# Edge-value scatter rebuilt as two f32r matmuls, with the attention prologue reordered on the scalar, tensor and vector engines

A Trainium2 kernel in raw Bass, reviewed for correctness before it was run.

## The reference

~~~python
import numpy as np
import jax
import jax.numpy as jnp
def _softmax(x, axis=-1):
    return jax.nn.softmax(x, axis=axis)
def _gelu(x):
    return jax.nn.gelu(x, approximate=True)
def _silu(x):
    return jax.nn.silu(x)
def _sigmoid(x):
    return jax.nn.sigmoid(x)
def _layernorm(x, axis=-1, eps=1e-05):
    m = jnp.mean(x, axis=axis, keepdims=True)
    v = jnp.var(x, axis=axis, keepdims=True)
    return (x - m) / jnp.sqrt(v + eps)
def _scatter_add(tgt, idx, src, axis=0):
    return tgt.at[idx].add(src)
def _segment_sum(src, seg, n):
    return jax.ops.segment_sum(src, seg, n)
kernel_name = 'mk_adj_resnorm_d1_adj_r2_92b42a'
def setup_inputs(seed: int=0):
    np.random.seed(seed)
    _w = jnp.asarray
    def _rec_inputs():
        import jax
        import jax.numpy as jnp
        _gk = jax.random.key(seed)
        x = -0.000125 + 0.9999 * jax.random.normal(jax.random.fold_in(_gk, 1), (32, 256, 128), jnp.float32)
        _a = jax.random.bernoulli(jax.random.fold_in(_gk, 2), 0.0625, (256, 256))
        _a = jnp.logical_or(_a, jnp.swapaxes(_a, -1, -2))
        _a = jnp.logical_or(_a, jnp.eye(256, dtype=bool))
        _af = _a.astype(jnp.float32)
        _af = _af * jax.random.uniform(jax.random.fold_in(_gk, 3), (256, 256), jnp.float32, 0.05, 0.999837)
        adj = _af
        return (x, adj)
    x, adj = _rec_inputs()
    def _L0_gnn_setup():
        import jax, jax.numpy as jnp
        import numpy as np
        NEG = -9000000000000000.0
        key = jax.random.key(seed)
        k1, k2, k3, k4 = jax.random.split(key, 4)
        B, N, F_in, F_out, MAX_E = (8192, 16, 128, 128, 128)
        inp = jax.random.normal(k1, (B, N, F_in), dtype=jnp.float32)
        adj = jax.random.uniform(k2, (N, N), dtype=jnp.float32)
        limit = 1.414 * np.sqrt(6.0 / (F_in + F_out))
        W = jax.random.uniform(k3, (2, F_in, F_out), dtype=jnp.float32, minval=-limit, maxval=limit)
        e = jnp.ones((1, MAX_E), dtype=jnp.float32)
        stdv = 1.0 / np.sqrt(F_out)
        bias = jax.random.uniform(k4, (F_out,), dtype=jnp.float32, minval=-stdv, maxval=stdv)
        return {'input': inp, 'adj': adj, 'W': W, 'e': e, 'bias': bias}
    _L0_gnn_all = _L0_gnn_setup()
    _L0_gnn_in = {k: v for k, v in _L0_gnn_all.items() if k in ('W', 'e', 'bias')}
    del _L0_gnn_all
    return {'x': x, 'adj': adj, 'L0_gnn_W': _L0_gnn_in['W'], 'L0_gnn_e': _L0_gnn_in['e'], 'L0_gnn_bias': _L0_gnn_in['bias']}
def reference(x, adj, L0_gnn_W, L0_gnn_e, L0_gnn_bias):
    import jax
    import jax.numpy as jnp
    def _L0_gnn_ref(input, adj, W, e, bias):
        import jax, jax.numpy as jnp
        import numpy as np
        NEG = -9000000000000000.0
        h0 = jnp.einsum('bnf,fg->bng', input, W[0])
        h1 = jnp.einsum('bnf,fg->bng', input, W[1])
        m = adj > 0
        idx = jnp.cumsum(m.reshape(-1).astype(jnp.int32)) - 1
        vals = e[0][idx].reshape(adj.shape)
        A = jnp.where(m, vals, jnp.float32(NEG))
        A = jax.nn.softmax(A, axis=1)
        M = jnp.eye(adj.shape[0], dtype=A.dtype)
        out = jnp.einsum('ij,bjg->big', A * M, h0) + jnp.einsum('ij,bjg->big', A * (1.0 - M), h1)
        return out + bias[None, None, :]
    x = _layernorm(x + _L0_gnn_ref(x, adj, L0_gnn_W, L0_gnn_e, L0_gnn_bias), axis=-1)
    return x
_drawn_inputs = setup_inputs
def setup_inputs(seed=0):
    import zlib
    import numpy as np
    out = dict(_drawn_inputs(seed))
    spreads = {'L0_gnn_e': (1.0, 0.6)}
    factors = {}
    for name, (base, spread) in spreads.items():
        noise = np.random.default_rng([zlib.crc32(name.encode()), seed]).standard_normal(out[name].shape)
        drawn = base * np.exp(spread * noise) if base else spread * noise
        out[name] = jnp.asarray(drawn.astype(out[name].dtype))
    for name, factor in factors.items():
        out[name] = (out[name] * factor).astype(out[name].dtype)
    return out
~~~

## The kernel before

This version passed the check below.

~~~python
import concourse.bass as bass
from concourse import mybir
from contextlib import ExitStack
fp32 = mybir.dt.float32
bf16 = mybir.dt.bfloat16
f32r = mybir.dt.float32r
ALU = mybir.AluOpType
ACT = mybir.ActivationFunctionType
AX = mybir.AxisListType
P = 128
NEG = 9000000000000000.0
EPS = 1e-5
RING = 4
def gnn_resnorm_kernel(nc, x, adj, W, e, bias, out):
    B, N, F = x.shape
    T = N // P
    GB = 2
    NG = B // GB
    ROUNDS = NG // RING
    C = GB * F
    GC = T * C
    E = e.shape[1]
    CAP = 200
    x_v = x.rearrange("(n b) (p t) f -> n p b t f", b=GB, t=T)
    out_v = out.rearrange("(n b) (p t) f -> n p b t f", b=GB, t=T)
    ctx = ExitStack()
    with ctx:
        def sb(name, shape, dt=fp32):
            return ctx.enter_context(nc.sbuf_tensor(name, shape, dt))
        def ps(name, shape, dt=fp32):
            return ctx.enter_context(nc.psum_tensor(name, shape, dt))
        def sem(name):
            return ctx.enter_context(nc.semaphore(name))
        ident = sb("ident", [P, P])
        ident_b = sb("ident_b", [P, P], bf16)
        ones = sb("ones", [P, P])
        before = sb("before", [P, P])
        rank_row = sb("rank_row", [P, E])
        rank1_col = sb("rank1_col", [P, 1])
        eps_col = sb("eps_col", [P, 1])
        w_sb = sb("w_sb", [P, 2, F])
        w_diff = sb("w_diff", [P, F])
        bias_sb = sb("bias_sb", [P, 1, F])
        e_col = sb("e_col", [P, 1])
        e_last = sb("e_last", [P, 1])
        adj_sb = sb("adj_sb", [P, T * N])
        mask = sb("mask", [P, T * N])
        count = sb("count", [P, T * N])
        local = sb("local", [P, T * N], bf16)
        first = sb("first", [P, 1])
        first_b = sb("first_b", [P, 1], bf16)
        end = sb("end", [P, 1])
        thr = sb("thr", [P, 1])
        begun = sb("begun", [P, E])
        owner_t = sb("owner_t", [P, E], bf16)
        owner = sb("owner", [P, P])
        want = sb("want", [P, 1])
        placed = sb("placed", [P, T * N])
        late = sb("late", [P, T * N])
        off_edge = sb("off_edge", [P, T * N])
        neg_logit = sb("neg_logit", [P, T, N])
        neg_max = sb("neg_max", [P, T])
        ex = sb("ex", [P, T, N])
        rowsum = sb("rowsum", [P, T])
        rinv = sb("rinv", [P, T])
        diag_m = sb("diag_m", [P, T, P])
        diag_row = sb("diag_row", [P, T, P])
        at_hi = sb("at_hi", [P, T, T, P], f32r)
        at_lo = sb("at_lo", [P, T, T, P], f32r)
        xs = [sb(f"xs{k}", [P, GB, T, F]) for k in range(RING)]
        xb = sb("xb", [P, NG, GB, T, F])
        ys = [sb(f"ys{k}", [P, GB, T, F]) for k in range(RING)]
        xt = [sb(f"xt{k}", [P, GB, T, P]) for k in range(RING)]
        h_hi = [sb(f"h_hi{k}", [P, T, GB, F], f32r) for k in range(RING)]
        h_lo = [sb(f"h_lo{k}", [P, T, GB, F], f32r) for k in range(RING)]
        zs = [sb(f"zs{k}", [P, GB, T, P]) for k in range(2)]
        ts = [sb(f"ts{k}", [P, T, GB, F]) for k in range(RING)]
        stats = [sb(f"stats{k}", [P, T * GB, 6]) for k in range(2)]
        mv = [sb(f"mv{k}", [P, T * GB, 2]) for k in range(2)]
        std = [sb(f"std{k}", [P, T * GB]) for k in range(2)]
        rstd = [sb(f"rstd{k}", [P, T * GB]) for k in range(2)]
        shift = [sb(f"shift{k}", [P, T * GB]) for k in range(2)]
        ps_x = [ps(f"ps_x{k}", [P, GB, T, P]) for k in range(2)]
        ps_h = [ps(f"ps_h{k}", [P, T, GB, F]) for k in range(2)]
        ps_o = [ps(f"ps_o{k}", [P, T, GB, F]) for k in range(2)]
        ps_a = ps("ps_a", [P, T * N])
        ps_b = ps("ps_b", [P, T * N])
        owner_ps = ps_b[:, P:P + P // 2].bitcast(bf16)
        x_in = [sem(f"x_in{k}") for k in range(RING)]
        y_stored = [sem(f"y_stored{k}") for k in range(RING)]
        adj_in, w_in, bias_in, e_in = sem("adj_in"), sem("w_in"), sem("bias_in"), sem("e_in")
        zeroed, consts, w_diff_ok = sem("zeroed"), sem("consts"), sem("w_diff_ok")
        mask_ok, count_ok, local_ok = sem("mask_ok"), sem("count_ok"), sem("local_ok")
        first_ps_ok, first_ok, thr_ok = sem("first_ps_ok"), sem("first_ok"), sem("thr_ok")
        begun_ok, owner_t_ok, owner_ps_ok = sem("begun_ok"), sem("owner_t_ok"), sem("owner_ps_ok")
        owner_ok, want_ok, placed_ok, sparse_ok = sem("owner_ok"), sem("want_ok"), sem("placed_ok"), sem("sparse_ok")
        e_neg_ok, off_edge_ok, late_ok, logit_ok = sem("e_neg_ok"), sem("off_edge_ok"), sem("late_ok"), sem("logit_ok")
        max_ok, exp_ok, rinv_ok = sem("max_ok"), sem("exp_ok"), sem("rinv_ok")
        diag_ok, diag_ps_ok, diag_row_ok = sem("diag_ok"), sem("diag_ps_ok"), sem("diag_row_ok")
        at_ps_ok, at_hi_ok, at_lo_ok = sem("at_ps_ok"), sem("at_hi_ok"), sem("at_lo_ok")
        xt_done, xt_ready = sem("xt_done"), sem("xt_ready")
        h_done, h_hi_ok, h_lo_ok = sem("h_done"), sem("h_hi_ok"), sem("h_lo_ok")
        biased, z_ready, mixed, summed = sem("biased"), sem("z_ready"), sem("mixed"), sem("summed")
        bn_done, var_ok, std_ok, rstd_ok, shift_ok = sem("bn_done"), sem("var_ok"), sem("std_ok"), sem("rstd_ok"), sem("shift_ok")
        normed_s, normed_v = sem("normed_s"), sem("normed_v")
        block = ctx.enter_context(nc.Block())
        def wait_count(eng, signal, count):
            if not isinstance(count, int) or count > 0:
                eng.wait_ge(signal, count)
        MIX, SUM, ROOT, NORM = 4, 5, 6, 7
        SCALE, BIAS = 3, 0
        PEEL = 2
        @block.sync
        def _(sp):
            def load(g, k):
                wait_count(sp, xt_done, g - RING + 1)
                wait_count(sp, biased, g - RING + 1)
                sp.dma_start(xs[k][:, :, :, :], x_v[g]).then_inc(x_in[k], 16)
            def store(g, k):
                sp.wait_ge(normed_s, g + 1)
                sp.wait_ge(normed_v, g + 1)
                sp.dma_start(out_v[g], ys[k][:, :, :, :]).then_inc(y_stored[k], 16)
            sp.dma_start(adj_sb[:, :], adj.rearrange("(p t) j -> p (t j)", t=T)).then_inc(adj_in, 16)
            for g in range(1, RING):
                load(g, g)
            for k in range(RING):
                sp.sem_inc(y_stored[k], 16)
            for g in range(RING, 2 * RING):
                load(g, g % RING)
            with sp.Fori(1, ROUNDS - 1) as r:
                g = r * RING
                for k in range(RING):
                    load(g + (RING + k), k)
                    store(g + (k - RING), k)
            for g in range(NG - 2 * RING, NG):
                store(g, g % RING)
            for k in range(RING):
                sp.wait_ge(y_stored[k], 16 * ROUNDS + 16)
        @block.gpsimd
        def _(pool):
            pool.memset(ident[:, :], 0.0).then_inc(zeroed, 1)
            pool.memset(before[:, :], 0.0).then_inc(zeroed, 1)
            pool.wait_ge(zeroed, 2)
            pool.affine_select(out=ident[:, :], in_=ident[:, :], compare_op=ALU.not_equal, fill=1.0,
                               base=0, pattern=[[-1, P]], channel_multiplier=1).then_inc(consts, 1)
            pool.affine_select(out=before[:, :], in_=before[:, :], compare_op=ALU.is_ge, fill=1.0,
                               base=0, pattern=[[-1, P]], channel_multiplier=1).then_inc(consts, 1)
            pool.iota(rank_row[:, :], pattern=[[1, E]], base=0, channel_multiplier=0,
                      allow_small_or_imprecise_dtypes=True).then_inc(consts, 1)
            pool.iota(rank1_col[:, :], pattern=[[1, 1]], base=1, channel_multiplier=1,
                      allow_small_or_imprecise_dtypes=True).then_inc(consts, 1)
            pool.wait_ge(consts, 1)
            pool.tensor_copy(ident_b[:, :], ident[:, :]).then_inc(consts, 1)
            pool.memset(ones[:, :], 1.0).then_inc(consts, 1)
            pool.memset(eps_col[:, :], EPS).then_inc(consts, 1)
            pool.wait_ge(w_in, 16)
            pool.tensor_tensor(w_diff[:, :], w_sb[:, 0, :], w_sb[:, 1, :], ALU.subtract).then_inc(w_diff_ok, 1)
            def add_bias(g, k, rounds):
                pool.wait_ge(x_in[k], rounds * 16 + 16)
                pool.tensor_tensor(xb[:, g, :, :, :].rearrange("p b t f -> p (b t) f"),
                                   xs[k][:, :, :, :].rearrange("p b t f -> p (b t) f"),
                                   bias_sb[:, :, :].broadcast_to([P, GB * T, F]), ALU.add).then_inc(biased, 1)
            def scale_by_diagonal(g, k):
                pool.wait_ge(xt_ready, g + 1)
                wait_count(pool, mixed, g - 1)
                pool.tensor_tensor(zs[k % 2][:, :, :, :].rearrange("p b t n -> p b (t n)"),
                                   xt[k][:, :, :, :].rearrange("p b t n -> p b (t n)"),
                                   diag_row[:, :, :].rearrange("p t n -> p (t n)").unsqueeze(1).broadcast_to([P, GB, T * P]),
                                   ALU.mult).then_inc(z_ready, 1)
            pool.wait_ge(bias_in, 16)
            for g in range(RING):
                add_bias(g, g, 0)
            pool.wait_ge(diag_row_ok, 1)
            for s in range(RING - 1, RING + BIAS):
                scale_by_diagonal(s - SCALE, (s - SCALE) % RING)
            with pool.Fori(1, ROUNDS) as r:
                g = r * RING
                for k in range(RING):
                    scale_by_diagonal(g + (k + BIAS - SCALE), (k + BIAS - SCALE) % RING)
                    add_bias(g + k, k, r)
            for s in range(NG + BIAS, NG + SCALE):
                scale_by_diagonal(s - SCALE, (s - SCALE) % RING)
        @block.scalar
        def _(act):
            act.dma_start(xs[0][:, :, :, :], x_v[0]).then_inc(x_in[0], 16)
            act.dma_start(w_sb[:, :, :], W.rearrange("w f g -> f w g")).then_inc(w_in, 16)
            act.dma_start(bias_sb[:, 0, :], bias.rearrange("(a f) -> a f", a=1).broadcast_to([P, F])).then_inc(bias_in, 16)
            act.dma_start(e_col[:, :], e.rearrange("a k -> k a")).then_inc(e_in, 16)
            act.dma_start(e_last[:, :], e[0:1, E - 1:E].broadcast_to([P, 1])).then_inc(e_in, 16)
            def copy_xt(g, k):
                act.wait_ge(xt_done, g + 1)
                wait_count(act, h_done, g - RING + 1)
                wait_count(act, z_ready, g - RING + 1)
                act.activation(xt[k][:, :, :, :], ps_x[k % 2][:, :, :, :], ACT.Copy).then_inc(xt_ready, 1)
            def copy_h_hi(g, k):
                act.wait_ge(h_done, g + 1)
                wait_count(act, mixed, g - RING + 1)
                act.activation(h_hi[k][:, :, :, :], ps_h[k % 2][:, :, :, :], ACT.Copy).then_inc(h_hi_ok, 1)
            def deviation(g, k):
                act.wait_ge(var_ok, g + 1)
                wait_count(act, rstd_ok, g - 1)
                act.activation(std[k % 2][:, :], mv[k % 2][:, :, 1], ACT.Sqrt,
                               bias=eps_col[:, :], scale=1.0).then_inc(std_ok, 1)
            def normalise(g, k, rounds):
                act.wait_ge(shift_ok, g + 1)
                act.wait_ge(y_stored[k], rounds * 16 + 16)
                for t in range(T - 1):
                    for b in range(GB):
                        j = t * GB + b
                        ins = act.activation(ys[k][:, b, t, :], ts[k][:, t, b, :], ACT.Identity,
                                             bias=shift[k % 2][:, j:j + 1], scale=rstd[k % 2][:, j:j + 1])
                ins.then_inc(normed_s, 1)
            for g in range(3):
                copy_xt(g, g)
            copy_h_hi(0, 0)
            act.wait_ge(max_ok, 1)
            for t in range(T):
                act.activation(ex[:, t, :], neg_logit[:, t, :], ACT.Exp, bias=neg_max[:, t:t + 1], scale=-1.0,
                               accum_out=rowsum[:, t:t + 1]).then_inc(exp_ok, 1)
            copy_xt(3, 3)
            copy_h_hi(1, 1)
            act.wait_ge(at_ps_ok, 1)
            act.activation(at_hi[:, :, :, :].rearrange("p s t n -> p (s t n)"), ps_a[:, :], ACT.Copy).then_inc(at_hi_ok, 1)
            act.wait_ge(diag_ps_ok, 1)
            act.activation(diag_row[:, :, :].rearrange("p t n -> p (t n)"), ps_b[:, 0:T * P], ACT.Copy).then_inc(diag_row_ok, 1)
            copy_h_hi(2, 2)
            act.wait_ge(consts, 7)
            def step(s, k, rounds):
                if not isinstance(s, int) or ROOT <= s < NG + ROOT:
                    deviation(s - ROOT, (k - ROOT) % RING)
                if not isinstance(s, int) or s < NG:
                    copy_xt(s, k)
                if not isinstance(s, int) or s <= NG:
                    copy_h_hi(s - 1, (k - 1) % RING)
                if not isinstance(s, int) or s >= NORM:
                    normalise(s - NORM, (k - NORM) % RING, rounds)
            for s in range(RING, PEEL * RING):
                step(s, s % RING, (s - NORM) // RING)
            with act.Fori(PEEL, ROUNDS) as r:
                for k in range(RING):
                    step(r * RING + k, k, r + (k - NORM) // RING)
            for s in range(NG, NG + NORM):
                step(s, s % RING, (s - NORM) // RING)
        @block.tensor
        def _(pe):
            def transposes(g, k, rounds):
                pe.wait_ge(x_in[k], rounds * 16 + 16)
                wait_count(pe, xt_ready, g - 1)
                for b in range(GB):
                    for t in range(T):
                        ins = pe.transpose(ps_x[k % 2][:, b, t, :], xs[k][:, b, t, :], ident[:, :])
                ins.then_inc(xt_done, 1)
            def h_products(g, k):
                pe.wait_ge(xt_ready, g + 1)
                wait_count(pe, h_lo_ok, g - 1)
                for b in range(GB):
                    for t in range(T):
                        ins = pe.matmul(ps_h[k % 2][:, t, b, :], xt[k][:, b, t, :], w_sb[:, 1, :], start=True, stop=True)
                ins.then_inc(h_done, 1)
            def mix(g, k):
                pe.wait_ge(h_lo_ok, g + 1)
                wait_count(pe, summed, g - 1)
                for t in range(T):
                    for s in range(T):
                        for n, (a, h) in enumerate(((at_hi, h_hi), (at_hi, h_lo), (at_lo, h_hi))):
                            pe.matmul(ps_o[k % 2][:, t, :, :], a[:, s, t, :], h[k][:, s, :, :],
                                      start=(t == 0 and s == 0 and n == 0), stop=False, skip_group_check=True)
                pe.wait_ge(z_ready, g + 1)
                for b in range(GB):
                    for t in range(T):
                        ins = pe.matmul(ps_o[k % 2][:, t, b, :], zs[k % 2][:, b, t, :], w_diff[:, :],
                                        start=False, stop=True, skip_group_check=True)
                ins.then_inc(mixed, 1)
            pe.wait_ge(consts, 1)
            transposes(0, 0, 0)
            pe.wait_ge(consts, 6)
            pe.wait_ge(count_ok, 1)
            pe.matmul(ps_a[:, 0:1], before[:, :], count[:, T * N - 1:T * N], start=True, stop=True).then_inc(first_ps_ok, 1)
            transposes(1, 1, 0)
            pe.wait_ge(owner_t_ok, 1)
            pe.transpose(owner_ps, owner_t[:, :], ident_b[:, :]).then_inc(owner_ps_ok, 1)
            pe.wait_ge(first_ok, 3)
            pe.matmul(ps_b[:, 0:1], owner_t[:, :], first_b[:, :], start=True, stop=True).then_inc(owner_ps_ok, 1)
            pe.wait_ge(local_ok, 1)
            pe.matmul(ps_a[:, :], owner_t[:, :], local[:, :], start=True, stop=True).then_inc(owner_ps_ok, 1)
            transposes(2, 2, 0)
            pe.wait_ge(owner_ok, 1)
            pe.wait_ge(placed_ok, 1)
            pe.matmul(ps_b[:, :], owner[:, :], placed[:, :], start=True, stop=True).then_inc(sparse_ok, 1)
            pe.wait_ge(w_in, 16)
            h_products(0, 0)
            transposes(3, 3, 0)
            h_products(1, 1)
            pe.wait_ge(exp_ok, T)
            for s in range(T):
                for t in range(T):
                    ins = pe.transpose(ps_a[:, (s * T + t) * P:(s * T + t + 1) * P], ex[:, t, s:N:T], ident[:, :])
            ins.then_inc(at_ps_ok, 1)
            pe.wait_ge(diag_ok, T)
            pe.matmul(ps_b[:, 0:T * P], ones[:, :], diag_m[:, :, :], start=True, stop=True).then_inc(diag_ps_ok, 1)
            h_products(2, 2)
            pe.wait_ge(w_diff_ok, 1)
            for s in range(RING, PEEL * RING):
                transposes(s, s % RING, 1)
                h_products(s - 1, (s - 1) % RING)
                if s == RING:
                    pe.wait_ge(at_hi_ok, 1)
                    pe.wait_ge(at_lo_ok, 1)
                mix(s - MIX, (s - MIX) % RING)
            with pe.Fori(PEEL, ROUNDS) as r:
                g = r * RING
                for k in range(RING):
                    transposes(g + k, k, r)
                    h_products(g + (k - 1), (k - 1) % RING)
                    mix(g + (k - MIX), (k - MIX) % RING)
            h_products(NG - 1, RING - 1)
            for g in range(NG - MIX, NG):
                mix(g, g % RING)
        @block.vector
        def _(dve):
            dve.wait_ge(adj_in, 16)
            dve.tensor_scalar(mask[:, :], adj_sb[:, :], 0.0, None, ALU.is_gt).then_inc(mask_ok, 1)
            dve.wait_ge(mask_ok, 1)
            dve.tensor_tensor_scan(count[:, :], mask[:, :], mask[:, :], 0.0, ALU.add, ALU.max).then_inc(count_ok, 1)
            dve.wait_ge(count_ok, 1)
            dve.scalar_tensor_tensor(local[:, :], count[:, :], float(CAP), mask[:, :], ALU.min, ALU.mult).then_inc(local_ok, 1)
            dve.wait_ge(first_ps_ok, 1)
            dve.tensor_copy(first[:, :], ps_a[:, 0:1]).then_inc(first_ok, 1)
            dve.wait_ge(first_ok, 1)
            dve.tensor_tensor(end[:, :], first[:, :], count[:, T * N - 1:T * N], ALU.add).then_inc(first_ok, 1)
            dve.tensor_scalar(begun[:, :], rank_row[:, :], first[:, :], None, ALU.is_ge).then_inc(begun_ok, 1)
            dve.tensor_copy(first_b[:, :], first[:, :]).then_inc(first_ok, 1)
            dve.tensor_scalar(thr[:, :], first[:, :], -1.0, float(E), ALU.mult, ALU.add).then_inc(thr_ok, 1)
            dve.wait_ge(first_ok, 3)
            dve.wait_ge(begun_ok, 1)
            dve.scalar_tensor_tensor(owner_t[:, :], rank_row[:, :], end[:, :], begun[:, :], ALU.is_lt, ALU.mult).then_inc(owner_t_ok, 1)
            dve.wait_ge(e_in, 32)
            dve.tensor_scalar(e_col[:, :], e_col[:, :], -1.0, None, ALU.mult).then_inc(e_neg_ok, 1)
            dve.tensor_scalar(e_last[:, :], e_last[:, :], -1.0, None, ALU.mult).then_inc(e_neg_ok, 1)
            dve.tensor_scalar(off_edge[:, :], mask[:, :], -NEG, NEG, ALU.mult, ALU.add).then_inc(off_edge_ok, 1)
            dve.wait_ge(thr_ok, 1)
            dve.wait_ge(e_neg_ok, 2)
            dve.scalar_tensor_tensor(late[:, :], count[:, :], thr[:, :], mask[:, :], ALU.is_gt, ALU.mult).then_inc(late_ok, 1)
            dve.wait_ge(late_ok, 1)
            dve.wait_ge(off_edge_ok, 1)
            dve.scalar_tensor_tensor(late[:, :], late[:, :], e_last[:, :], off_edge[:, :], ALU.mult, ALU.add).then_inc(late_ok, 1)
            dve.wait_ge(owner_ps_ok, 3)
            dve.tensor_tensor(want[:, :], rank1_col[:, :], ps_b[:, 0:1], ALU.subtract).then_inc(want_ok, 1)
            dve.tensor_copy(owner[:, :], owner_ps).then_inc(owner_ok, 1)
            dve.wait_ge(want_ok, 1)
            dve.tensor_scalar(placed[:, :], ps_a[:, :], want[:, :], e_col[:, :], ALU.is_equal, ALU.mult).then_inc(placed_ok, 1)
            dve.wait_ge(late_ok, 2)
            dve.wait_ge(sparse_ok, 1)
            dve.tensor_tensor(neg_logit[:, :, :].rearrange("p t n -> p (t n)"), ps_b[:, :], late[:, :], ALU.add).then_inc(logit_ok, 1)
            dve.wait_ge(logit_ok, 1)
            dve.tensor_reduce(neg_max[:, :], neg_logit[:, :, :], AX.X, ALU.min).then_inc(max_ok, 1)
            def split_h_lo(g, k):
                dve.wait_ge(h_hi_ok, g + 1)
                wait_count(dve, mixed, g - RING + 1)
                dve.tensor_tensor(h_lo[k][:, :, :, :], ps_h[k % 2][:, :, :, :], h_hi[k][:, :, :, :].bitcast(fp32),
                                  ALU.subtract).then_inc(h_lo_ok, 1)
            def add_residual(g, k):
                dve.wait_ge(mixed, g + 1)
                dve.wait_ge(biased, g + 1)
                wait_count(dve, normed_s, g - RING + 1)
                for t in range(T):
                    ins = dve.scalar_tensor_tensor(ts[k][:, t, :, :], ps_o[k % 2][:, t, :, :], rinv[:, t:t + 1],
                                                   xb[:, g, :, t, :], ALU.mult, ALU.add)
                ins.then_inc(summed, 1)
            def statistics(g, k):
                dve.wait_ge(summed, g + 1)
                for t in range(T):
                    for b in range(GB):
                        ins = dve.bn_stats(stats[k % 2][:, t * GB + b, :], ts[k][:, t, b, :])
                ins.then_inc(bn_done, 1)
            def invert(g, k):
                dve.wait_ge(std_ok, g + 1)
                wait_count(dve, normed_s, g - 1)
                dve.reciprocal(rstd[k % 2][:, :], std[k % 2][:, :]).then_inc(rstd_ok, 1)
            def aggregate(g, k):
                for j in range(T * GB):
                    ins = dve.bn_aggr(mv[k % 2][:, j, :], stats[k % 2][:, j, :])
                ins.then_inc(var_ok, 1)
            def shifts(g, k):
                dve.wait_ge(rstd_ok, g + 1)
                dve.scalar_tensor_tensor(shift[k % 2][:, :], mv[k % 2][:, :, 0], -1.0, rstd[k % 2][:, :],
                                         ALU.mult, ALU.mult).then_inc(shift_ok, 1)
            def normalise(g, k, rounds):
                dve.wait_ge(y_stored[k], rounds * 16 + 16)
                t = T - 1
                for b in range(GB):
                    j = t * GB + b
                    ins = dve.tensor_scalar(ys[k][:, b, t, :], ts[k][:, t, b, :], mv[k % 2][:, j, 0:1],
                                            rstd[k % 2][:, j:j + 1], ALU.subtract, ALU.mult)
                ins.then_inc(normed_v, 1)
            split_h_lo(0, 0)
            dve.wait_ge(exp_ok, T)
            for t in range(T):
                dve.tensor_tensor(diag_m[:, t, :], ex[:, t, t:N:T], ident[:, :], ALU.mult).then_inc(diag_ok, 1)
            dve.reciprocal(rinv[:, :], rowsum[:, :]).then_inc(rinv_ok, 1)
            dve.wait_ge(at_hi_ok, 1)
            dve.tensor_tensor(at_lo[:, :, :, :].rearrange("p s t n -> p (s t n)"), ps_a[:, :],
                              at_hi[:, :, :, :].rearrange("p s t n -> p (s t n)").bitcast(fp32),
                              ALU.subtract).then_inc(at_lo_ok, 1)
            split_h_lo(1, 1)
            split_h_lo(2, 2)
            dve.wait_ge(rinv_ok, 1)
            def step(s, k, rounds):
                looped = not isinstance(s, int)
                if looped or SUM <= s < NG + SUM:
                    add_residual(s - SUM, (k - SUM) % RING)
                    statistics(s - SUM, (k - SUM) % RING)
                    dve.wait_ge(bn_done, s - SUM + 1)
                if looped or ROOT <= s < NG + ROOT:
                    invert(s - ROOT, (k - ROOT) % RING)
                if looped or SUM <= s < NG + SUM:
                    aggregate(s - SUM, (k - SUM) % RING)
                if looped or ROOT <= s < NG + ROOT:
                    shifts(s - ROOT, (k - ROOT) % RING)
                    normalise(s - ROOT, (k - ROOT) % RING, rounds)
                if looped or s <= NG:
                    split_h_lo(s - 1, (k - 1) % RING)
            for s in range(RING, PEEL * RING):
                step(s, s % RING, (s - ROOT) // RING)
            with dve.Fori(PEEL, ROUNDS) as r:
                for k in range(RING):
                    step(r * RING + k, k, r + (k - ROOT) // RING)
            for s in range(NG, NG + ROOT):
                step(s, s % RING, (s - ROOT) // RING)
_INS = ['x', 'adj', 'L0_gnn_W', 'L0_gnn_e', 'L0_gnn_bias']
_OUTS = [((32, 256, 128), 'float32')]
def kernel(**inputs):
    import numpy as _np
    import concourse.bacc as _bacc
    from concourse import mybir as _mybir
    from concourse.bass_utils import run_bass_kernel_spmd as _run
    nc = _bacc.Bacc("TRN2", target_bir_lowering=False, num_devices=1)
    arrays, args = {}, []
    for name in _INS:
        a = _np.ascontiguousarray(inputs[name])
        arrays[f"in_{name}_dram"] = a
        args.append(nc.dram_tensor(f"in_{name}_dram", a.shape, _mybir.dt.from_np(a.dtype), kind="ExternalInput").ap())
    for i, (shape, dtype) in enumerate(_OUTS):
        dt = _mybir.dt.from_np(_np.dtype(dtype))
        args.append(nc.dram_tensor(f"out_{i}_dram", shape, dt, kind="ExternalOutput").ap())
    gnn_resnorm_kernel(nc, *args)
    r = _run(nc, [arrays], core_ids=[0])
    got = tuple(r.results[0][f"out_{i}_dram"] for i in range(len(_OUTS)))
    return got[0]
~~~

## The change

The change shortens the serial prologue that builds the attention matrix. The value of each edge is folded into the owner matrix as a high and a low f32r part, so one fp32 matmul becomes two f32r matmuls accumulating in `ps_b`, with a 0/1 `placed` as the moving operand. The small `e` loads are issued ahead of the weight loads. Work on the first `h` groups is moved behind the softmax steps, so that logits, exponentials and transposes come earlier on every engine.

~~~diff
--- before.py
+++ after.py
@@ -52,11 +52,14 @@
         end = sb("end", [P, 1])
         thr = sb("thr", [P, 1])
         begun = sb("begun", [P, E])
         owner_t = sb("owner_t", [P, E], bf16)
-        owner = sb("owner", [P, P])
+        e_hi = sb("e_hi", [P, 1], f32r)
+        e_lo = sb("e_lo", [P, 1])
+        owner_hi = sb("owner_hi", [P, P], f32r)
+        owner_lo = sb("owner_lo", [P, P], f32r)
         want = sb("want", [P, 1])
-        placed = sb("placed", [P, T * N])
+        placed = sb("placed", [P, T * N], f32r)
         late = sb("late", [P, T * N])
         off_edge = sb("off_edge", [P, T * N])
         neg_logit = sb("neg_logit", [P, T, N])
         neg_max = sb("neg_max", [P, T])
@@ -182,12 +185,12 @@
                 scale_by_diagonal(s - SCALE, (s - SCALE) % RING)
         @block.scalar
         def _(act):
             act.dma_start(xs[0][:, :, :, :], x_v[0]).then_inc(x_in[0], 16)
+            act.dma_start(e_col[:, :], e.rearrange("a k -> k a")).then_inc(e_in, 16)
+            act.dma_start(e_last[:, :], e[0:1, E - 1:E].broadcast_to([P, 1])).then_inc(e_in, 16)
             act.dma_start(w_sb[:, :, :], W.rearrange("w f g -> f w g")).then_inc(w_in, 16)
             act.dma_start(bias_sb[:, 0, :], bias.rearrange("(a f) -> a f", a=1).broadcast_to([P, F])).then_inc(bias_in, 16)
-            act.dma_start(e_col[:, :], e.rearrange("a k -> k a")).then_inc(e_in, 16)
-            act.dma_start(e_last[:, :], e[0:1, E - 1:E].broadcast_to([P, 1])).then_inc(e_in, 16)
             def copy_xt(g, k):
                 act.wait_ge(xt_done, g + 1)
                 wait_count(act, h_done, g - RING + 1)
                 wait_count(act, z_ready, g - RING + 1)
@@ -211,19 +214,19 @@
                                              bias=shift[k % 2][:, j:j + 1], scale=rstd[k % 2][:, j:j + 1])
                 ins.then_inc(normed_s, 1)
             for g in range(3):
                 copy_xt(g, g)
-            copy_h_hi(0, 0)
             act.wait_ge(max_ok, 1)
             for t in range(T):
                 act.activation(ex[:, t, :], neg_logit[:, t, :], ACT.Exp, bias=neg_max[:, t:t + 1], scale=-1.0,
                                accum_out=rowsum[:, t:t + 1]).then_inc(exp_ok, 1)
+            copy_h_hi(0, 0)
             copy_xt(3, 3)
-            copy_h_hi(1, 1)
             act.wait_ge(at_ps_ok, 1)
             act.activation(at_hi[:, :, :, :].rearrange("p s t n -> p (s t n)"), ps_a[:, :], ACT.Copy).then_inc(at_hi_ok, 1)
             act.wait_ge(diag_ps_ok, 1)
             act.activation(diag_row[:, :, :].rearrange("p t n -> p (t n)"), ps_b[:, 0:T * P], ACT.Copy).then_inc(diag_row_ok, 1)
+            copy_h_hi(1, 1)
             copy_h_hi(2, 2)
             act.wait_ge(consts, 7)
             def step(s, k, rounds):
                 if not isinstance(s, int) or ROOT <= s < NG + ROOT:
@@ -259,8 +262,11 @@
                 ins.then_inc(h_done, 1)
             def mix(g, k):
                 pe.wait_ge(h_lo_ok, g + 1)
                 wait_count(pe, summed, g - 1)
+                if isinstance(g, int) and g == 0:
+                    pe.wait_ge(at_hi_ok, 1)
+                    pe.wait_ge(at_lo_ok, 1)
                 for t in range(T):
                     for s in range(T):
                         for n, (a, h) in enumerate(((at_hi, h_hi), (at_hi, h_lo), (at_lo, h_hi))):
                             pe.matmul(ps_o[k % 2][:, t, :, :], a[:, s, t, :], h[k][:, s, :, :],
@@ -283,30 +289,28 @@
             pe.matmul(ps_b[:, 0:1], owner_t[:, :], first_b[:, :], start=True, stop=True).then_inc(owner_ps_ok, 1)
             pe.wait_ge(local_ok, 1)
             pe.matmul(ps_a[:, :], owner_t[:, :], local[:, :], start=True, stop=True).then_inc(owner_ps_ok, 1)
             transposes(2, 2, 0)
-            pe.wait_ge(owner_ok, 1)
+            pe.wait_ge(owner_ok, 2)
             pe.wait_ge(placed_ok, 1)
-            pe.matmul(ps_b[:, :], owner[:, :], placed[:, :], start=True, stop=True).then_inc(sparse_ok, 1)
+            pe.matmul(ps_b[:, :], owner_hi[:, :], placed[:, :], start=True, stop=False)
+            pe.matmul(ps_b[:, :], owner_lo[:, :], placed[:, :], start=False, stop=True).then_inc(sparse_ok, 1)
             pe.wait_ge(w_in, 16)
             h_products(0, 0)
             transposes(3, 3, 0)
-            h_products(1, 1)
             pe.wait_ge(exp_ok, T)
             for s in range(T):
                 for t in range(T):
                     ins = pe.transpose(ps_a[:, (s * T + t) * P:(s * T + t + 1) * P], ex[:, t, s:N:T], ident[:, :])
             ins.then_inc(at_ps_ok, 1)
+            h_products(1, 1)
             pe.wait_ge(diag_ok, T)
             pe.matmul(ps_b[:, 0:T * P], ones[:, :], diag_m[:, :, :], start=True, stop=True).then_inc(diag_ps_ok, 1)
             h_products(2, 2)
             pe.wait_ge(w_diff_ok, 1)
             for s in range(RING, PEEL * RING):
                 transposes(s, s % RING, 1)
                 h_products(s - 1, (s - 1) % RING)
-                if s == RING:
-                    pe.wait_ge(at_hi_ok, 1)
-                    pe.wait_ge(at_lo_ok, 1)
                 mix(s - MIX, (s - MIX) % RING)
             with pe.Fori(PEEL, ROUNDS) as r:
                 g = r * RING
                 for k in range(RING):
@@ -323,33 +327,36 @@
             dve.wait_ge(mask_ok, 1)
             dve.tensor_tensor_scan(count[:, :], mask[:, :], mask[:, :], 0.0, ALU.add, ALU.max).then_inc(count_ok, 1)
             dve.wait_ge(count_ok, 1)
             dve.scalar_tensor_tensor(local[:, :], count[:, :], float(CAP), mask[:, :], ALU.min, ALU.mult).then_inc(local_ok, 1)
+            dve.tensor_scalar(off_edge[:, :], mask[:, :], -NEG, NEG, ALU.mult, ALU.add).then_inc(off_edge_ok, 1)
             dve.wait_ge(first_ps_ok, 1)
             dve.tensor_copy(first[:, :], ps_a[:, 0:1]).then_inc(first_ok, 1)
             dve.wait_ge(first_ok, 1)
             dve.tensor_tensor(end[:, :], first[:, :], count[:, T * N - 1:T * N], ALU.add).then_inc(first_ok, 1)
             dve.tensor_scalar(begun[:, :], rank_row[:, :], first[:, :], None, ALU.is_ge).then_inc(begun_ok, 1)
             dve.tensor_copy(first_b[:, :], first[:, :]).then_inc(first_ok, 1)
-            dve.tensor_scalar(thr[:, :], first[:, :], -1.0, float(E), ALU.mult, ALU.add).then_inc(thr_ok, 1)
             dve.wait_ge(first_ok, 3)
             dve.wait_ge(begun_ok, 1)
             dve.scalar_tensor_tensor(owner_t[:, :], rank_row[:, :], end[:, :], begun[:, :], ALU.is_lt, ALU.mult).then_inc(owner_t_ok, 1)
+            dve.tensor_scalar(thr[:, :], first[:, :], -1.0, float(E), ALU.mult, ALU.add).then_inc(thr_ok, 1)
             dve.wait_ge(e_in, 32)
-            dve.tensor_scalar(e_col[:, :], e_col[:, :], -1.0, None, ALU.mult).then_inc(e_neg_ok, 1)
             dve.tensor_scalar(e_last[:, :], e_last[:, :], -1.0, None, ALU.mult).then_inc(e_neg_ok, 1)
-            dve.tensor_scalar(off_edge[:, :], mask[:, :], -NEG, NEG, ALU.mult, ALU.add).then_inc(off_edge_ok, 1)
+            dve.tensor_scalar(e_hi[:, :], e_col[:, :], -1.0, None, ALU.mult).then_inc(e_neg_ok, 1)
+            dve.wait_ge(e_neg_ok, 2)
+            dve.scalar_tensor_tensor(e_lo[:, :], e_col[:, :], -1.0, e_hi[:, :].bitcast(fp32), ALU.mult, ALU.subtract).then_inc(e_neg_ok, 1)
             dve.wait_ge(thr_ok, 1)
-            dve.wait_ge(e_neg_ok, 2)
             dve.scalar_tensor_tensor(late[:, :], count[:, :], thr[:, :], mask[:, :], ALU.is_gt, ALU.mult).then_inc(late_ok, 1)
+            dve.wait_ge(owner_ps_ok, 3)
+            dve.tensor_tensor(want[:, :], rank1_col[:, :], ps_b[:, 0:1], ALU.subtract).then_inc(want_ok, 1)
+            dve.wait_ge(e_neg_ok, 3)
+            dve.tensor_scalar(owner_hi[:, :], owner_ps, e_hi[:, :].bitcast(fp32), None, ALU.mult).then_inc(owner_ok, 1)
+            dve.tensor_scalar(owner_lo[:, :], owner_ps, e_lo[:, :], None, ALU.mult).then_inc(owner_ok, 1)
+            dve.wait_ge(want_ok, 1)
+            dve.tensor_scalar(placed[:, :], ps_a[:, :], want[:, :], None, ALU.is_equal).then_inc(placed_ok, 1)
             dve.wait_ge(late_ok, 1)
             dve.wait_ge(off_edge_ok, 1)
             dve.scalar_tensor_tensor(late[:, :], late[:, :], e_last[:, :], off_edge[:, :], ALU.mult, ALU.add).then_inc(late_ok, 1)
-            dve.wait_ge(owner_ps_ok, 3)
-            dve.tensor_tensor(want[:, :], rank1_col[:, :], ps_b[:, 0:1], ALU.subtract).then_inc(want_ok, 1)
-            dve.tensor_copy(owner[:, :], owner_ps).then_inc(owner_ok, 1)
-            dve.wait_ge(want_ok, 1)
-            dve.tensor_scalar(placed[:, :], ps_a[:, :], want[:, :], e_col[:, :], ALU.is_equal, ALU.mult).then_inc(placed_ok, 1)
             dve.wait_ge(late_ok, 2)
             dve.wait_ge(sparse_ok, 1)
             dve.tensor_tensor(neg_logit[:, :, :].rearrange("p t n -> p (t n)"), ps_b[:, :], late[:, :], ALU.add).then_inc(logit_ok, 1)
             dve.wait_ge(logit_ok, 1)
@@ -392,13 +399,13 @@
                     j = t * GB + b
                     ins = dve.tensor_scalar(ys[k][:, b, t, :], ts[k][:, t, b, :], mv[k % 2][:, j, 0:1],
                                             rstd[k % 2][:, j:j + 1], ALU.subtract, ALU.mult)
                 ins.then_inc(normed_v, 1)
-            split_h_lo(0, 0)
             dve.wait_ge(exp_ok, T)
             for t in range(T):
                 dve.tensor_tensor(diag_m[:, t, :], ex[:, t, t:N:T], ident[:, :], ALU.mult).then_inc(diag_ok, 1)
             dve.reciprocal(rinv[:, :], rowsum[:, :]).then_inc(rinv_ok, 1)
+            split_h_lo(0, 0)
             dve.wait_ge(at_hi_ok, 1)
             dve.tensor_tensor(at_lo[:, :, :, :].rearrange("p s t n -> p (s t n)"), ps_a[:, :],
                               at_hi[:, :, :, :].rearrange("p s t n -> p (s t n)").bitcast(fp32),
                               ALU.subtract).then_inc(at_lo_ok, 1)
~~~

## The check

The check is the build for the chip, then a run in the instruction-level simulator with its race detector on. The run must end, and the outputs must be finite and agree with the reference within bounds. The ways it can end:

A. it passes
B. a data race: two accesses to the same memory (SBUF, PSUM or DRAM) that nothing orders, a PSUM bank conflict among them
C. a semaphore race: a wait that different increments can meet, or an increment or clear that is not ordered with a wait and can change what the wait sees
D. deadlock or hang: instructions wait on each other for ever, whether the build finds the cycle, the simulator stops, or the run times out
E. NaN or inf turns up in an output or on the way
F. wrong values: finite, but they differ from the reference by more than the check allows
G. a read of memory that was never written or still holds another tile's data, or an access out of bounds
H. the build refuses the kernel: no space, an operand or instruction that the hardware rules do not allow, or a check of the builder such as low-precision accumulation
I. the chip stops the program with an error

## The review, before the run

**Prologue cycles (highest risk).** All three reordered queues were walked together.
- PE: sparse matmuls, `h_products(0, 0)`, `transposes(3, 3, 0)`, wait `exp_ok`, transposes into `ps_a`, `h_products(1, 1)`, wait `diag_ok`, `h_products(2, 2)`.
- ACT: `copy_xt` 0..2, wait `max_ok`, Exp, `copy_h_hi(0, 0)`, `copy_xt(3, 3)`, at_hi, diag_row, `copy_h_hi` 1 and 2.
- DVE: logits, wait `exp_ok`, diag_m, rinv, `split_h_lo(0, 0)`, at_lo, splits 1 and 2.

Exp needs only the sparse matmuls. Before those, PE needs `xt_ready` 1, which ACT gives before it blocks on `max_ok`. `copy_h_hi(0, 0)` needs `h_done` 1, and `copy_xt(3, 3)` needs `xt_done` 4. PE issues both before its `exp_ok` wait.

`h_products(2, 2)` waits for `h_lo_ok` 1. That comes from `split_h_lo(0, 0)`, which needs only `h_hi_ok` 1. `split_h_lo(1, 1)` needs `h_hi_ok` 2, which ACT gives after diag_row; diag_row needs `diag_ps_ok`, behind diag_m only. There is no cycle.

**`ps_b`.** The owner transpose and `ps_b[:, 0:1]` are written before `owner_ps_ok` reaches 3, and DVE waits for 3. DVE then reads column 0 for `want` and reads `owner_ps` twice.
- PE overwrites the bank only after `pe.wait_ge(owner_ok, 2)` and `pe.wait_ge(placed_ok, 1)`. Exactly two increments of `owner_ok` exist. `placed` follows `want_ok`, so all three reads are finished.
- The pair is `start=True, stop=False` then `start=False, stop=True`, with nothing else on that bank between. Only the second increments `sparse_ok`, and PE finishes in order.
- The later diagonal matmul waits for `diag_ok`, which follows the logit read.

**`ps_a`.** `first` is read before `first_ok` reaches 3, and PE waits for 3 before the full-width write. `placed` reads it before `placed_ok`. The attention transposes come after `exp_ok`. ACT reads for at_hi, and DVE reads only after `at_hi_ok`. No two engines share the bank at once.

**`ps_h`.** Group 2 reuses bank 0 after `h_lo_ok` 1, and group 3 reuses bank 1 after `h_lo_ok` 2. Each split follows the ACT copy through `h_hi_ok`. Moving group 1 changes neither.

**Vector-engine dependences.** `e_neg_ok` counts e_last, e_hi, e_lo. The wait for 2 precedes `e_lo`, so the third increment cannot satisfy it early, and the wait for 3 precedes both owner products. `late_ok`, `off_edge_ok`, `thr_ok` and `want_ok` each still have a wait before the reader. `off_edge` now runs earlier, but `mask_ok` was already waited. `e_in` still totals 32.

**Attention operands in `mix`.** The at_hi/at_lo waits now sit under `isinstance(g, int) and g == 0`. Group 0 is issued with an integer at s = 4, and every later mix follows it on PE. The loop's symbolic `g` skips the waits harmlessly.

**Dtypes and build rules.** Both operands of the new matmuls are f32r, and each is written by an instruction with f32r output. The pattern matches `at_hi` with `h_hi`. The scalar pointer is `e_hi[:, :].bitcast(fp32)`. The output is 512 fp32 columns, exactly one bank as the Trainium skill's PSUM page allows. Each owner product has one PSUM tensor input. The extra SBUF is about 0.5 KiB per partition, and PSUM stays at eight banks.

**Numerics.** `owner_hi[r, p]` is e_hi[r] or zero, and `placed` is exactly 0 or 1. The sum is therefore e_hi plus the rounded remainder of -e, so only the residual's rounding is lost. The sign is right: `e_col` is no longer negated in place, both parts carry the -1, and `e_last` is still negated for the late edges. Off-edge entries have `local` 0 while `want` is at least 1, so `ps_b` is zero there and `off_edge` supplies 9e15. Counts up to 200 are exact in bf16.

**Least trust.** The `owner_hi`/`owner_lo` pair deserves least: a bf16 PSUM view times a per-partition scalar, written as f32r and then fed to PE. A builder restriction or a missing wait would show there. The quoted waits close the ordering, and existing f32r uses support the dtype.

Chances: A 93%, B 2%, C 1%, D 1%, E 0.3%, F 1%, G 0.3%, H 1.2%, I 0.2%.
Forecast: A

## The result

The version passed the check.

## Which parts matter

Each of these was run through the same check:

- the change without its part at lines 327 to 344 (from `dve.wait_ge(first_ps_ok, 1)`) of the kernel before: deadlocked ("DeadlockException: Deadlock detected! / simulate(): machine quiescent with 24 timeline(s) still parked — deadlock: /   core 0 I-216: parked on SemWait { wait: SyncWait { sync_type: semaphore, id: 137, ant_name: Some("diag_row_ok"), wait_mode: sem_ge_imm, wait_value: Some(1), wait_reg: None }, receive_overhead_ns: 8 }")

## Why

The version passed, so every wait was met and the values were in bounds. Three places carried the risk.

**The `ps_b` handover.** PE puts the owner transpose and column 0 into `ps_b`, and later overwrites the whole bank with the sparse pair.
- DVE reads the bank three times before that. `want` and the two owner products come after `dve.wait_ge(owner_ps_ok, 3)`.
- PE holds the overwrite behind `pe.wait_ge(owner_ok, 2)` and `pe.wait_ge(placed_ok, 1)`. The two owner products give exactly two increments, and `placed` comes after `dve.wait_ge(want_ok, 1)`.
- A wait left at 1 would have left the second product without a wait of its own on PE. `placed_ok`, which DVE raises after both products in its queue, would still have held PE back until then (not run).
- In the sparse pair the first matmul has `start=True` and the second `start=False`. The second therefore adds to the first, and only it raises `sparse_ok`.

**The run with a part left out.** Without the part at lines 327 to 344, the simulator ended in a deadlock. By line number that part covers the new `e_hi`/`e_lo` code and the inserted `want`, owner and `placed` block, while the later hunk lines still delete the old block.
- On that reading nothing raises `owner_ok`. PE stops at `pe.wait_ge(owner_ok, 2)`, which in its queue stands before the matmul that raises `sparse_ok`.
- DVE's wait on `sparse_ok` stands before the reduce that raises `max_ok`. ACT's wait on `max_ok` stands before the copy that raises `diag_row_ok`. Pool's `pool.wait_ge(diag_row_ok, 1)` stands before its scaling work.
- The printed line shows only the `diag_row_ok` wait, one of 24 parked timelines. The head of the chain is read from the code. If the inserted block had stayed, `dve.wait_ge(e_neg_ok, 3)` with only two increments would hang as well.
- The run shows that this part belongs with the rest of the change: `owner_ok` is now waited to 2 elsewhere. It does not test the dtype split or the reordering on ACT and PE.

**The reordered queues.**
- ACT now blocks on `max_ok` before `copy_h_hi(0, 0)`. PE reaches the sparse pair before any `h_products`, and besides the loads that ACT issues first it needs from ACT only `xt_ready` 1 for `transposes(2, 2, 0)`. ACT gives that in its first loop.
- `h_products(2, 2)` needs `h_lo_ok` 1. `split_h_lo(0, 0)` supplies it and waits only for `h_hi_ok` 1. On ACT, `copy_h_hi(0, 0)` comes before the wait on `at_ps_ok`.
- Had `copy_h_hi(1, 1)` stayed first on ACT, before `act.wait_ge(at_ps_ok, 1)`, it would have waited for `h_done` 2. PE raises that after the attention transposes, so this would delay ACT without closing a cycle (not run).
- `copy_h_hi(0, 0)` placed after `copy_h_hi(2, 2)` would be wrong in another way. `h_hi_ok` is a counter, so `copy_h_hi(1, 1)` would raise it to 1, and `split_h_lo(0, 0)` could then read `h_hi[0]` before it is written (not run).

**Numbers.** `e_hi` and `e_lo` both carry the factor -1, and `e_lo` is the remainder after `e_hi`. `placed` is 0 or 1, so the two matmuls rebuild -e up to the rounding of the residual. `e_last` is still negated. `e_neg_ok` is waited to 2 before `e_lo` and to 3 before the owner products. The pass confirms the bounds but not the size of the error.

The attention operands keep their guard. `if isinstance(g, int) and g == 0` places both waits before the first mix, and PE issues every later mix behind it.

## On a chip

The pass leaves open how the TensorE and the f32r writes round the `e_hi`/`e_lo` split on silicon, and whether the reordered prologue is faster; nothing shown gives either. The Trainium skill's PSUM page does describe the clear-then-accumulate behaviour that the sparse pair uses, as measured on trn2.

## The review in hindsight

The forecast was right. The deciding steps were the walk of all three reordered queues and the count "Exactly two increments of `owner_ok` exist", set against `pe.wait_ge(owner_ok, 2)`. The run with a part left out deadlocked. Read from the line numbers, that is because these increments go missing, so the count was the right thing to check.

The queue walk was also right to test `h_products(2, 2)` against `split_h_lo(0, 0)`. That is the one place where a PE wait in the prologue depends on the moved ACT and DVE steps for group 0.

The review's trust in the f32r numerics rested on the existing `at_hi` and `h_hi` uses, not on a stated precision. The pass bears it out within the bounds. No real flaw in the reasoning shows.

## What to carry to other kernels

When a change replaces one producer by two that each raise the consumer's semaphore, update the consumer's wait to the new count and check that both increments exist. Here a version that kept the new waits without one of the changed parts deadlocked, and the only wait in the printed text was far downstream. When queue order moves on several engines at once, write each queue out, follow every wait to the increment that brings the semaphore to its count, and check that this increment is the one meant and does not itself stand behind the wait.
